# A change to a kernel

A Trainium2 kernel in raw Bass for eight cores. Each change is traced through the code before it is run; then its result is given, and at the end why.

## The inputs

From the reference program:

~~~python
kernel_name = 'mk_seq_postln_d1_jaxref_1024_e2bbf3'
def setup_inputs(seed: int = 0):
    np.random.seed(seed)
    _w = jnp.asarray
    def _L0_attn_setup():
        import jax, jax.numpy as jnp
        import numpy as np
        B, T, E, H = (1, 2048, 1024, 16)
        HD = E // H
        key = jax.random.key(seed)
        ks = jax.random.split(key, 8)
        s = 0.02
        mk = lambda k, sh: jax.random.normal(k, sh, jnp.float32) * s
        return {'x': jax.random.normal(ks[0], (B, T, E), jnp.float32), 'wq': mk(ks[1], (E, E)), 'bq': jnp.zeros((E,), jnp.float32), 'wk': mk(ks[2], (E, E)), 'bk': jnp.zeros((E,), jnp.float32), 'wv': mk(ks[3], (E, E)), 'bv': jnp.zeros((E,), jnp.float32), 'wg': mk(ks[4], (E, E)), 'bg': jnp.zeros((E,), jnp.float32), 'wo': mk(ks[5], (E, E)), 'bo': jnp.zeros((E,), jnp.float32), 'wd': mk(ks[6], (H, E)), 'bd': jnp.zeros((H,), jnp.float32), 'gamma': jnp.ones((E,), jnp.float32), 'beta': jnp.zeros((E,), jnp.float32)}
    _L0_attn_in = _L0_attn_setup()
    def _L0_ffn_setup():
        import jax, jax.numpy as jnp
        import numpy as np
        B, K, D = (128, 32, 1024)
        E = 32
        H = int(D * 0.25)
        def _rsqrt_uniform(key, shape, d):
            bound = d ** (-0.5)
            return jax.random.uniform(key, shape, jnp.float32, -bound, bound)
        key = jax.random.key(seed)
        ks = jax.random.split(key, 7)
        return {'x': jax.random.normal(ks[0], (B, K, D), jnp.float32), 'router_w': _rsqrt_uniform(ks[1], (E, D), D), 'router_b': _rsqrt_uniform(ks[2], (E,), D), 'weights1': _rsqrt_uniform(ks[3], (E, D, H), H), 'bias1': _rsqrt_uniform(ks[4], (E, H), H), 'weights2': _rsqrt_uniform(ks[5], (E, H, D), D), 'bias2': _rsqrt_uniform(ks[6], (E, D), D)}
    _L0_ffn_in = _L0_ffn_setup()
    _d = {
        "L0_attn_x": _L0_attn_in["x"],
        "L0_attn_wq": _L0_attn_in["wq"],
        "L0_attn_bq": _L0_attn_in["bq"],
        "L0_attn_wk": _L0_attn_in["wk"],
        "L0_attn_bk": _L0_attn_in["bk"],
        "L0_attn_wv": _L0_attn_in["wv"],
        "L0_attn_bv": _L0_attn_in["bv"],
        "L0_attn_wg": _L0_attn_in["wg"],
        "L0_attn_bg": _L0_attn_in["bg"],
        "L0_attn_wo": _L0_attn_in["wo"],
        "L0_attn_bo": _L0_attn_in["bo"],
        "L0_attn_wd": _L0_attn_in["wd"],
        "L0_attn_bd": _L0_attn_in["bd"],
        "L0_attn_gamma": _L0_attn_in["gamma"],
        "L0_attn_beta": _L0_attn_in["beta"],
        "L0_ffn_router_w": _L0_ffn_in["router_w"],
        "L0_ffn_router_b": _L0_ffn_in["router_b"],
        "L0_ffn_weights1": _L0_ffn_in["weights1"],
        "L0_ffn_bias1": _L0_ffn_in["bias1"],
        "L0_ffn_weights2": _L0_ffn_in["weights2"],
        "L0_ffn_bias2": _L0_ffn_in["bias2"],
    }
    _x0 = _d["L0_attn_x"]
    _d["L0_attn_x"] = jax.random.normal(jax.random.fold_in(jax.random.key(seed), 1), (8, 4096, 1024), dtype=_x0.dtype)
    del _x0
    return _d
~~~

## The kernel

This version passes the check below. Parts that the changes do not touch are left out, as marked.

~~~python
import math
import numpy as np
import concourse.bass as bass
import concourse.mybir as mybir
from concourse.bass_utils import run_bass_kernel_spmd
from concourse.bass import IndirectOffsetOnAxis
F32 = mybir.dt.float32
BF16 = mybir.dt.bfloat16
AF = mybir.ActivationFunctionType
ALU = mybir.AluOpType
AXX = mybir.AxisListType.X
D = 1024
H = 16
HD = 64
NE = 32
HF = 256
# ... lines 17 to 19 left out
SPE = 256
RP = 1028
# ... lines 22 to 179 left out
def host_constants(T):
    c = {}
    c["cIdent"] = np.eye(128, dtype=np.float32)
# ... lines 183 to 195 left out
    c["cJ"] = np.broadcast_to(np.arange(512, dtype=np.float32), (128, 512)).copy()
# ... lines 197 to 203 left out
    c["cEx"] = np.broadcast_to(ex, (128, 16)).copy()
# ... lines 205 to 212 left out
    c["cOnesB"] = np.ones((128, 128), dtype=np.float32)
    c["cRevE"] = np.broadcast_to(NE - np.arange(NE, dtype=np.float32), (128, NE)).copy()
    c["cIdF"] = np.eye(16, dtype=np.float32)
    c["cSc"] = np.broadcast_to(np.array([-5.0 * LN2C, 1e-5],
# ... lines 217 to 219 left out
CONST_SPECS = {
    "cIdent": (lambda T: [128, 128], BF16),
# ... lines 222 to 232 left out
    "cOnesB": (lambda T: [128, 128], BF16),
# ... lines 234 to 243 left out
    def take(self, shape, dt, align=None):
        n = int(np.prod(shape[1:]))
        if align:
            self.off = (self.off + align - 1) // align * align
        if dt in (F32, mybir.dt.int32, mybir.dt.uint32):
            if self.off % 2:
                self.off += 1
            n *= 2
        v = self.t[:shape[0], self.off:self.off + n]
        self.off += n
        assert self.off <= self.n, f"carve overflow {self.off} > {self.n}"
        if dt in (F32, mybir.dt.int32, mybir.dt.uint32):
            v = v.bitcast(dt)
        if len(shape) == 3:
            v = v.rearrange("p (a b) -> p a b", a=shape[1], b=shape[2])
        elif len(shape) == 4:
            v = v.rearrange("p (a b c) -> p a b c", a=shape[1], b=shape[2],
                            c=shape[3])
        return v
def build_program(T=4096, detect_races=True):
    nc = bass.Bass("TRN2", target_bir_lowering=False,
                   detect_race_conditions=detect_races)
    NTB = T // 512
    NQ4 = T // 1024
    NTC = T // 128
# ... lines 269 to 273 left out
    for b in ["bq", "bk", "bv", "bg", "bo", "gamma", "beta"]:
# ... lines 275 to 277 left out
    ap["rw"] = nc.dram_tensor("rw", [NE, D], F32, kind="ExternalInput").ap()
    ap["rb"] = nc.dram_tensor("rb", [NE], F32, kind="ExternalInput").ap()
    ap["w1"] = nc.dram_tensor("w1", [NE, D, HF], F32, kind="ExternalInput").ap()
    ap["b1"] = nc.dram_tensor("b1", [NE, HF], F32, kind="ExternalInput").ap()
    ap["w2"] = nc.dram_tensor("w2", [NE, HF, D], F32, kind="ExternalInput").ap()
    ap["b2"] = nc.dram_tensor("b2", [NE, D], F32, kind="ExternalInput").ap()
# ... lines 284 to 286 left out
    sc = {}
    sc["rw"] = nc.dram_tensor("rw_bf", [NE, D], BF16, kind="Internal").ap()
    sc["w1"] = nc.dram_tensor("w1_bf", [NE, D, HF], BF16, kind="Internal").ap()
    sc["w2"] = nc.dram_tensor("w2_bf", [NE, HF, D], BF16, kind="Internal").ap()
    sc["x"] = nc.dram_tensor("x_bf", [T, D], BF16, kind="Internal").ap()
    sc["b2"] = nc.dram_tensor("b2_bf", [NE, D], BF16, kind="Internal").ap()
    sc["gt"] = nc.dram_tensor("gt_sc", [D, T], BF16, kind="Internal").ap()
    sc["ot"] = nc.dram_tensor("ot_sc", [D, T], BF16, kind="Internal").ap()
    sc["xs"] = nc.dram_tensor("xs_sc", [NE * SPE + T, RP], BF16, kind="Internal").ap()
    from contextlib import ExitStack
    es = ExitStack()
    def sb(name, shape, dt):
        return es.enter_context(nc.sbuf_tensor(name, shape, dt))
    MEMN = 103936
    mem = sb("mem", [128, MEMN], BF16)
    cb = {}
    for name, (shfn, dt) in CONST_SPECS.items():
        if name in STREAMED_CONSTS:
            continue
        cb[name] = sb(name + "_s", shfn(T), dt)
# ... lines 307 to 313 stand in the diff
    gsum = sb("gsum", [128, 8, T // 512], F32)
    gsq = sb("gsq", [128, 8, T // 512], F32)
    gnsc = sb("gnsc", [128, 8], F32)
    gnbi = sb("gnbi", [128, 8], F32)
    smal = sb("smal", [128, 64], F32)
    NCONST = 16 * (len(cb) + 11)
    def sem(name):
        return es.enter_context(nc.semaphore(name))
    nc.const_aps.register(F32, -5.0 * LN2C, cb["cSc"][:, 0:1])
    nc.const_aps.register(F32, 1e-5, cb["cSc"][:, 1:2])
    NPR = H // 2
    plan = Plan(NPR, NTB)
    NT = plan.nt
    PER = NT // NPR
    TILES, ENTS, SEGS = plan.tiles, plan.entries, plan.segs
    esF = ExitStack()
    cv = Carver(mem, MEMN)
# ... lines 331 to 368 left out
    xsum = cv.take([128, 8, NTB], F32)
# ... lines 370 to 386 left out
    Sp = [esF.enter_context(nc.psum_tensor(f"S{i}", [128, 1024], F32)) for i in range(2)]
    od = esF.enter_context(nc.psum_tensor("od", [128, 1024], F32))
# ... lines 389 to 397 left out
    s_ffn = sem("ffn_staged")
# ... lines 399 to 447 left out
    UNITS = NPR * NTB
    XLAST = max(plan.turn[k] for k in plan.order if k[0] in ("K", "Q", "V", "G")) + 1
    U7 = UNITS - NTB
# ... lines 451 to 455 left out
    def norm_act(e, i):
        a, b = PARTS[i]
        e.wait_ge(s_gnv, i + 1)
        e.activation(out=gnl[:, a:b], in_=gnv[:, a:b], func=AF.Ln, bias=1e-5, scale=1.0
# ... lines 460 to 462 left out
    def gate(e, key):
# ... lines 464 to 467 left out
        e.activation(out=egt[:, :], in_=rg[k % 2][:, :], func=AF.Tanh,
                     bias=hbg[:, key[1]:key[1] + 1], scale=0.5).then_inc(s_ge, 1)
    with nc.Block("blkF") as blk:
        @blk.gpsimd
        def _(e):
# ... lines 473 to 480 left out
            def scale_v(p, tb):
# ... lines 482 to 484 left out
                e.tensor_tensor(vh[:, p % 2, 4 * tb:4 * tb + 4, :]
# ... lines 486 to 490 left out
                                .broadcast_to([128, 4, 2, 64]), ALU.mult).then_inc(s_vh, 1)
            def ffn(k):
                e_, cc = divmod(k, 10)
                if cc < 8:
                    e.dma_start(out=sc["w1"][e_, :, :].rearrange("(p c) f -> c p f", c=8)[cc],
                                in_=ap["w1"][e_, 128 * cc:128 * (cc + 1), :],
                                allow_slow_non_contiguous=True).then_inc(s_ffn, 16)
                else:
                    cc -= 8
                    e.dma_start(out=sc["w2"][e_, :, :].rearrange("(p c) f -> c p f", c=2)[cc],
                                in_=ap["w2"][e_, 128 * cc:128 * (cc + 1), :],
                                allow_slow_non_contiguous=True).then_inc(s_ffn, 16)
            NFF = 10 * NE
            NZ = (NE * SPE + T) // 128
            NX = T // 256
            e.memset(ztile[:, 0:1024], 0.0).then_inc(s_zt, 1)
            e.memset(ztile[:, 1024:1026].bitcast(mybir.dt.uint32), NOID).then_inc(s_zt, 1)
            e.memset(ztile[:, 1026:1028].bitcast(F32), -1.0).then_inc(s_zt, 1)
            e.dma_start(out=wdr[:, :], in_=ap["wd"][:, :]).then_inc(s_wd, 16)
            e.wait_ge(s_zt, 3)
            load_rows(0)
            load_rows(1)
            for tb in range(NTB):
                if tb >= 2:
                    e.wait_ge(s_xtr, 8 * (tb - 1))
                for ts_ in range(4):
                    r0 = 512 * tb + 128 * ts_
                    e.dma_start(out=xrow[:, tb % 2, ts_, :], in_=ap["x"][r0:r0 + 128, :]
                                ).then_inc(s_x[tb % 2], 16)
                if tb == 1:
# ... lines 521 to 528 stand in the diff
            load_rows(4)
            done, late = 0, len(plan.order) - EARLY - 120
            for i, key in enumerate(plan.order[EARLY:]):
                if key[0] in ("W", "O") and WNO[key] + 2 < len(WSEQ):
                    load_rows(WNO[key] + 2)
                elif key[0] == "V":
                    scale_v(key[1], key[2])
                while done < min(NFF + NZ + NX, (NFF + NZ + NX) * (i + 1) // late):
                    if done < NFF:
                        ffn(done)
                    elif done < NFF + NX:
                        r0 = 256 * (done - NFF)
                        e.dma_start(out=sc["x"][r0:r0 + 256, :], in_=ap["x"][r0:r0 + 256, :]
                                    ).then_inc(s_ffn, 16)
                    else:
                        z = done - NFF - NX
# ... lines 545 to 551 stand in the diff
            for name in cb:
                e.dma_start(out=cb[name][...], in_=ap[name][...]).then_inc(s_const, 16)
                nconst += 16
            for b in ["bq", "bk", "bv", "bg", "gamma", "beta"]:
                e.dma_start(out=pp[b][:, :], in_=ap[b].rearrange("(c p) -> p c", p=128),
                            allow_slow_non_contiguous=True).then_inc(s_const, 16)
                nconst += 16
            e.dma_start(out=bd_pp[:, :], in_=ap["bd"].rearrange("(p o) -> p o", o=1),
                        allow_slow_non_contiguous=True).then_inc(s_const, 16)
            for dst, name in ((cj5, "cJ"), (ckq, "cKQ"), (ckc, "cKC"), (cex, "cEx")):
                e.dma_start(out=dst[:, :], in_=ap[name][:, :]).then_inc(s_const, 16)
            nconst += 80
            assert nconst == NCONST
            e.dma_start(out=b1_pp[:, :, :], in_=ap["b1"].rearrange("e (h p) -> p e h", p=128),
                        allow_slow_non_contiguous=True).then_inc(s_b1, 16)
            def load_cs(g):
                if g >= 2:
                    e.wait_ge(s_kv, 2 * (g - 1))
                tb = g % NTB
# ... lines 571 to 574 left out
            def store_o(u):
                p, qt = divmod(u, NTB)
                e.wait_ge(s_on, u + 1)
                e.dma_start(out=sc["ot"][128 * p:128 * (p + 1), 512 * qt:512 * (qt + 1)],
# ... lines 579 to 581 left out
            for key in plan.order:
                if key[0] == "QR" and 8 * key[1] + key[2] + 2 < UNITS:
                    load_cs(8 * key[1] + key[2] + 2)
                elif key[0] == "G":
# ... lines 586 to 588 left out
                    e.dma_start(out=sc["gt"][128 * p:128 * (p + 1), 512 * tb:512 * (tb + 1)],
# ... lines 590 to 592 left out
                elif key == ("N", 0, 0):
# ... lines 594 to 598 left out
                    for j in range(NIT + 4):
# ... lines 600 to 602 left out
                        if j < NIT:
                            e.dma_start(out=ogb[:, j % 4, 0, :],
                                        in_=sc["ot"][128 * c:128 * (c + 1), q0:q0 + 1024]
                                        ).then_inc(s_ogl[j % 4], 16)
                        e.dma_start(out=ogb[:, j % 4, 1, :],
                                    in_=sc["gt"][128 * c:128 * (c + 1), q0:q0 + 1024]
# ... lines 609 to 613 left out
        def _(e):
# ... lines 615 to 617 left out
            def chunk(key, c):
# ... lines 619 to 623 left out
                if kind in ("W", "O"):
# ... lines 625 to 627 left out
                    for dc in range(4 * c, 4 * c + 4):
                        mm = e.transpose(rgb[k % 2][:, 128 * dc:128 * (dc + 1)],
                                         wrow[:, i % 2, 128 * dc:128 * (dc + 1)],
                                         cb["cIdent"][:, :])
                elif kind in ("K", "Q", "G"):
# ... lines 633 to 635 left out
                    mm = e.matmul(bank[:, :], wT[:, w, c, :], xT[:, c, 512 * tb:512 * (tb + 1)],
                                  start=(c == 0), stop=(c == 7))
                elif kind == "N":
                    a, b = PARTS[tb]
                    e.wait_ge(s_gns, tb + 1)
                    mm = e.matmul(bank[:, 0:2 * (b - a)], cb["cBlk"][:, :], gnr[:, :, a:b],
                                  start=True, stop=True)
                elif kind in ("KR", "QR"):
                    e.wait_ge(s_ring, plan.turn[kind[0], p, tb] + 1)
                    mm = e.matmul(bank[:, :], cb["cPerm"][:, :], qts[:, "KQ".index(kind[0]), :],
                                  start=True, stop=True)
                else:
# ... lines 648 to 650 left out
                    for dc in range(8):
                        mm = e.matmul(bank[:, 128 * c:128 * (c + 1)], xT[:, dc, t0:t0 + 128],
                                      wT[:, 2, dc, :], start=(dc == 0), stop=(dc == 7))
                if c == plan.chunks(key) - 1:
                    mm.then_inc(s_grp, 1)
# ... lines 656 to 660 left out
            def x_transposes(tb):
                e.wait_ge(s_x[tb % 2], 64 * (tb // 2 + 1))
                for dc in range(8):
# ... lines 664 to 666 left out
                    for ts_ in range(4):
                        mm = e.transpose(Spb[i % 4][:, 128 * ts_:128 * (ts_ + 1)],
                                         xrow[:, tb % 2, ts_, 128 * dc:128 * (dc + 1)],
                                         cb["cIdent"][:, :])
                    mm.then_inc(s_xtr, 1)
# ... lines 672 to 674 left out
            for tb in range(NTB):
                if tb + 1 < NTB:
# ... lines 677 to 682 left out
            for dc in range(8):
                mm = e.transpose(od[:, :].bitcast(BF16)[:, 16 * dc:16 * (dc + 1)],
                                 wdr[:, 128 * dc:128 * (dc + 1)], cb["cIdent"][0:16, 0:16])
            mm.then_inc(s_dp, 1)
            e.wait_ge(s_dv, 3)
            for dc in range(8):
                mm = e.matmul(od[0:16, 512:513], wdT[:, dc, :], xmb[:, dc:dc + 1],
                              start=(dc == 0), stop=(dc == 7))
            mm.then_inc(s_dp, 1)
            e.wait_ge(s_dv, 8)
            e.matmul(od[:, 0:16], on16[:, :], ldg[:, :], start=True, stop=True).then_inc(s_dp, 1)
            def entry_o(x):
# ... lines 695 to 698 left out
                mm = None
                for h in range(2):
                    mm = e.matmul(od[64 * h:64 * h + 64, c0:c1],
# ... lines 702 to 705 left out
                return mm
            def entry_d(x, quad, h, start, zero=False):
# ... lines 708 to 711 left out
                elif kind == 0:
                    st = cb["cOnesB"][:, 0:32]
                else:
                    st = wbf[:, 2 * p + h, kt:kt + 1].broadcast_to([128, 32])
# ... lines 716 to 724 left out
            for n in range(plan.nit):
                if n < NT:
# ... lines 727 to 731 left out
                    for h in range(2):
                        mm = e.matmul(Sp[n % 2][:, 512 * h:512 * (h + 1)],
# ... lines 734 to 736 left out
                    mm.then_inc(s_S, 1)
# ... lines 738 to 752 left out
                if plan.rows[n]:
# ... lines 754 to 757 left out
                    while x < x1:
                        if x + 1 < x1 and whole(x) and whole(x + 1):
                            for h in range(2):
                                entry_d(x, 0, h, x == s["first"])
                                mm = entry_d(x + 1, 1, h, not odd_open)
                            odd_open = True
                            x += 2
                        else:
                            for h in range(2):
                                mm = entry_d(x, 0, h, x == s["first"])
                            x += 1
                    if x1 - 1 == s["last"]:
                        if not odd_open:
                            for h in range(2):
                                mm = entry_d(s["first"], 1, h, True, zero=True)
                        mm.then_inc(s_seg, 1)
                if plan.sel_at[n]:
# ... lines 775 to 781 left out
                    e.matmul(rg[k % 2][:, :], cb["cSel"][:, :], dbf[:, :], start=True, stop=True
# ... lines 783 to 790 left out
        def _(e):
            for tb in range(NTB):
# ... lines 793 to 800 left out
            e.activation(out=dch[:, 4:5], in_=dch[:, 3:4], func=AF.Exp, bias=-5.0 * LN2C,
# ... lines 802 to 828 left out
        def _(e):
            def rope(p, tb, isq, dst):
# ... lines 831 to 844 left out
                e.tensor_tensor(dst[:, p % 2, 512 * tb:512 * (tb + 1)], rt1[:, :], rt2[:, :],
# ... lines 846 to 900 left out
            def read_segment(sg):
# ... lines 902 to 926 left out
                elif qt < 4:
# ... lines 928 to 934 left out
                    e.scalar_tensor_tensor(a2, a2, col, ejt[:, :].rearrange("p (o q) -> p o q", o=1)
                                           .broadcast_to([128, 2, 512]), ALU.mult, ALU.mult
# ... lines 937 to 955 left out
            def divide(u):
                p, qt = divmod(u, 8)
                e.wait_ge(s_rc, 4 * u + 4)
                if u >= U7:
                    dst = og[:, NPR - 1, 512 * qt:512 * (qt + 1)]
                    e.wait_ge(s_grp, XLAST)
                else:
                    dst = onb[:, u % 2, :]
# ... lines 964 to 966 left out
                e.scalar_tensor_tensor(dst, oacc[:, u % 2, 0:512], 1.0,
# ... lines 968 to 972 left out
                e.scalar_tensor_tensor(sqj[:, :], dst, 1.0, dst,
                                       ALU.mult, ALU.mult, accum_out=gsq[:, p, qt:qt + 1]
                                       ).then_inc(s_sqd, 1)
            def norm_sums(i):
                a, b = PARTS[i]
                bv = pp["bv"][:, a:b]
                e.wait_ge(s_sqd, NTB * b)
# ... lines 980 to 1005 left out
            def gated(j):
                c, q0 = j // 4, 1024 * (j % 4)
                dst = og[:, c, q0:q0 + 1024]
                own = j < NIT
                o = ogb[:, j % 4, 0, :] if own else dst
# ... lines 1011 to 1019 left out
                e.tensor_tensor(dst, o, ogb[:, j % 4, 1, :], ALU.mult).then_inc(s_ogm, 1)
# ... lines 1021 to 1031 left out
            e.wait_ge(s_xev, 8 * NTB)
# ... lines 1033 to 1045 left out
            e.tensor_scalar(ldg[:, :], cb["cIdF"][0:16, 0:16], dch[:, 6:7], None, ALU.mult
# ... lines 1047 to 1050 left out
            e.tensor_tensor(wcol[:, :, :],
                            ckc[:, :].rearrange("p (o k) -> p o k", o=1).broadcast_to([128, H, NKT]),
                            ldB[:, :].rearrange("p (h o) -> p h o", o=1).broadcast_to([128, H, NKT]),
# ... lines 1054 to 1061 left out
            e.tensor_tensor(ctab[:, :, :],
                            cex[:, :].rearrange("p (o k) -> p o k", o=1).broadcast_to([128, NPR, 16]),
                            ldp[:, :].rearrange("p (h o) -> p h o", o=1).broadcast_to([128, NPR, 16]),
# ... lines 1065 to 1098 left out
                    gated(OG_AT[n])
            norm_factors(1)
            for j in range(NIT, NIT + 4):
                gated(j)
    esF.close()
    esC = ExitStack()
    U32 = mybir.dt.uint32
    NXB = 4
    x0 = 8 * T + 4 * T
    x2v = mem[:, x0:x0 + NTC * RP].rearrange("p (t d) -> p t d", d=RP)
    cv = Carver(mem, MEMN)
    cv.off = x0 + NTC * RP
    xr = cv.take([128, 4, 1024], BF16)
    sln = cv.take([128, 3, 1024], F32)
# ... lines 1113 to 1120 stand in the diff
    lst = cv.take([128, 7, NTC], F32)
    mstat = cv.take([128, 16], F32)
    ssum = cv.take([128, 2, 2], F32)
    ssq = cv.take([128, 2, 2], F32)
    msk = cv.take([128, 32, NE], BF16)
    run = cv.take([128, 33, NE], BF16)
    rt_mx = cv.take([128, 8], F32)
    rt_eq = cv.take([128, 8, NE], F32)
    rt_val = cv.take([128, 8, NE], F32)
    rt_m = cv.take([128, 8], F32)
    rt_tmp = cv.take([128, 8, NE], F32)
    rt_r = cv.take([128, 8], F32)
    rt_e = cv.take([128, 8], F32)
    rt_ov = cv.take([128, 8], F32)
# ... lines 1135 to 1137 left out
    cvx = Carver(mem[:, x0:x0 + NTC * RP], NTC * RP)
# ... lines 1139 to 1144 left out
    WB = ([wsp[:, i, :, :] for i in (2, 3)]
          + [og[:, :, 512 * k:512 * (k + 1)] for k in range(NTB)]
          + [wsp[:, i, :, :] for i in (0, 1)])
    NWB = len(WB)
    def w1v(n):
        return WB[n % NWB][:, 0:4, :].rearrange("p c (o f) -> p c o f", o=2)
    def w2v(n):
        return WB[n % NWB][:, 4:8, :]
    pt = [esC.enter_context(nc.psum_tensor(f"pt{i}", [128, 1024], BF16)) for i in range(2)]
    ph = [esC.enter_context(nc.psum_tensor(f"ph{i}", [128, 512], F32)) for i in range(2)]
    pz = [esC.enter_context(nc.psum_tensor(f"pz{i}", [128, 1024], F32)) for i in range(2)]
    x2id = x2v[:, :, 1024:1026].bitcast(U32)
    x2ex = x2v[:, :, 1026:1028].bitcast(F32)
    BAT = [(0, 8), (8, 16), (16, 24), (24, 28), (28, 32)]
    RD0 = [1]
    for (t0, t1) in BAT:
# ... lines 1161 to 1166 stand in the diff
    s_res = sem("residual_added")
    s_lsq = sem("ln1_squared")
    s_lva = sem("ln1_variance_step")
    s_lsd = sem("ln1_deviation")
    s_lrs = sem("ln1_factors_step")
    s_x2 = sem("x2_normalised")
    s_tid = sem("token_ids_written")
    s_x2t = sem("x2T_transposed")
    s_x2e = sem("x2T_evacuated")
    s_lgt = sem("logits_done")
    s_rank = sem("ranks_done")
    s_rd = sem("router_step")
    s_cnt = sem("counts_pe")
    s_scat = sem("xs_scattered")
    s_w1l = [sem(f"w1_landed{i}") for i in range(NWB)]
    s_w2l = [sem(f"w2_landed{i}") for i in range(NWB)]
    s_b2l = sem("b2_landed")
    s_xsl = [sem(f"xs_landed{i}") for i in range(NXB)]
    s_xst = sem("xsT_transposed")
    s_xse = sem("xsT_evacuated")
    s_w1 = sem("w1_done")
    s_h = sem("h_relu")
    s_w2 = sem("w2_done")
    s_s1 = sem("y_plus_x")
    s_idc = sem("ids_copied")
    s_sq = sem("ln2_squared")
    s_va = sem("ln2_variance_step")
    s_sd = sem("ln2_deviation")
    s_rs = sem("ln2_factors_step")
    s_nm = sem("ln2_normalised")
    s_os = [sem(f"out_scattered{i}") for i in range(4)]
    nmean = mstat[:, 0:4].rearrange("p (a b) -> p a b", a=2)
    nvar = mstat[:, 4:8].rearrange("p (a b) -> p a b", a=2)
    nstd = mstat[:, 8:12].rearrange("p (a b) -> p a b", a=2)
    nbia = mstat[:, 12:16].rearrange("p (a b) -> p a b", a=2)
    nrst = smal[:, 0:4].rearrange("p (a b) -> p a b", a=2)
    def load_w(e, n):
        q = n % NWB
        if n >= NWB:
            e.wait_ge(s_w1, 2 * (n - NWB) + 2)
        e.dma_start(out=w1v(n), in_=sc["w1"][n, :, :].rearrange("(p c o) f -> p c o f", c=4, o=2)
                    ).then_inc(s_w1l[q], 16)
        if n >= NWB:
            e.wait_ge(s_w2, 2 * (n - NWB) + 2)
        e.dma_start(out=w2v(n),
                    in_=sc["w2"][n, :, :].rearrange("(p k) (h f) -> p (k h) f", k=2, h=2)
                    ).then_inc(s_w2l[q], 16)
    def load_x(e, n):
        if n >= NXB:
            e.wait_ge(s_s1, 2 * (n - NXB) + 2)
            e.wait_ge(s_idc, n - NXB + 1)
        e.dma_start(out=xsr[:, n % NXB, :, :],
                    in_=sc["xs"][SPE * n:SPE * (n + 1), :].rearrange("(b p) d -> p b d", p=128)
                    ).then_inc(s_xsl[n % NXB], 16)
    with nc.Block("blkT") as blk:
        @blk.sync
        def _(e):
            for t in range(NTC):
                if t >= 4:
                    e.wait_ge(s_res, t - 3)
                e.dma_start(out=xr[:, t % 4, :], in_=sc["x"][128 * t:128 * (t + 1), :]
                            ).then_inc(s_xr[t % 4], 16)
                if t == 3:
                    load_w(e, 0)
# ... lines 1231 to 1244 stand in the diff
                if n + NWB < NE:
                    load_w(e, n + NWB)
            for i in range(4):
                e.wait_ge(s_xr[i], 16 * (NTC // 4))
            for i in range(4):
# ... lines 1250 to 1259 stand in the diff
                          ).then_inc(s_tid, 1)
            e.wait_ge(s_tid, 1)
            for b, (t0, t1) in enumerate(BAT):
                e.wait_ge(s_rd, RD0[b + 1])
                for t in range(t0, t1):
                    e.indirect_dma_start(sc["xs"][:, :],
                                         IndirectOffsetOnAxis(idxall[:, t:t + 1], 0),
                                         x2v[:, t, :], None).then_inc(s_scat, 16)
            for m in range(NE):
                for b in range(2):
                    k = 2 * m + b
                    e.wait_ge(s_nm, k + 1)
                    e.wait_ge(s_idc, m + 1)
                    e.indirect_dma_start(out[:, :],
                                         IndirectOffsetOnAxis(ids[:, 2 * (m % NXB) + b:2 * (m % NXB) + b + 1], 0),
                                         oout[:, k % 4, :], None, bounds_check=last_row,
                                         oob_is_err=False).then_inc(s_os[k % 4], 16)
            for i in range(4):
                e.wait_ge(s_os[i], 16 * (2 * NE // 4))
        @blk.tensor
        def _(e):
            def project(t):
                if t >= 2:
                    e.wait_ge(s_res, t - 1)
                for c in range(8):
                    for nh in range(2):
                        e.matmul(pz[t % 2][:, 512 * nh:512 * (nh + 1)],
# ... lines 1287 to 1296 stand in the diff
                if t >= 2:
                    e.wait_ge(s_x2e, t - 1)
                for dc in range(8):
                    mm = e.transpose(pt[t % 2][:, 128 * dc:128 * (dc + 1)],
                                     x2v[:, t, 128 * dc:128 * (dc + 1)], cb["cIdent"][:, :])
                mm.then_inc(s_x2t, 1)
            def logits(t):
                b = [t0 <= t < t1 for (t0, t1) in BAT].index(True)
                if t == 0:
                    e.wait_ge(s_rw, 128)
                if t == BAT[b][0] and b >= 2:
                    e.wait_ge(s_rd, RD0[b - 1])
                e.wait_ge(s_x2e, t + 1)
                i = t - BAT[b][0]
# ... lines 1311 to 1318 stand in the diff
                e.wait_ge(s_rd, RD0[b] + 5 + t1 - t0)
                e.matmul(dst, cb["cLTs"][:, :], msk[:, t0:t1, :], start=True, stop=False)
                e.matmul(dst, cb["cOnesB"][:, :], run[:, t0:t1, :], start=False, stop=True
                         ).then_inc(s_rank, 1)
            def xst_group(n, g):
                i = 2 * n + g
                if i >= 2:
                    e.wait_ge(s_xse, i - 1)
                for dc in range(8):
                    mm = e.transpose(pt[g][:, 128 * dc:128 * (dc + 1)],
                                     xsr[:, n % NXB, g, 128 * dc:128 * (dc + 1)],
                                     cb["cIdent"][:, :])
                mm.then_inc(s_xst, 1)
            def second(m):
# ... lines 1333 to 1339 stand in the diff
                    for kc in range(2):
                        for nh in range(2):
                            e.matmul(pz[b][:, 512 * nh:512 * (nh + 1)],
                                     hts[:, m % 2, 256 * kc + 128 * b:256 * kc + 128 * (b + 1)],
                                     w2v(m)[:, 2 * kc + nh, :],
# ... lines 1345 to 1352 stand in the diff
                if s < NTC:
                    project(s)
                if 0 <= s - 3 < NTC:
                    x2_transposes(s - 3)
# ... lines 1357 to 1363 stand in the diff
            e.matmul(pz[0][:, 0:NE], cb["cOnesB"][:, :], run[:, 32, :],
                     start=True, stop=True).then_inc(s_cnt, 1)
            for n in range(NE):
                if n == 0:
                    e.wait_ge(s_xsl[0], 16)
                    xst_group(0, 0)
                    xst_group(0, 1)
                if n + 1 < NE:
                    e.wait_ge(s_xsl[(n + 1) % NXB], 16 * ((n + 1) // NXB + 1))
                    xst_group(n + 1, 0)
                    xst_group(n + 1, 1)
                e.wait_ge(s_xse, 2 * n + 2)
                e.wait_ge(s_w1l[n % NWB], 16 * (n // NWB + 1))
                if n >= 2:
                    e.wait_ge(s_h, 2 * (n - 1))
                for hh in range(2):
                    for dc in range(8):
                        mm = e.matmul(ph[n % 2][:, 256 * hh:256 * (hh + 1)],
                                      w1v(n)[:, dc // 2, dc % 2, 128 * hh:128 * (hh + 1)],
                                      xst[:, n % 2, dc, :], start=(dc == 0), stop=(dc == 7))
                    mm.then_inc(s_w1, 1)
# ... lines 1385 to 1390 left out
        def _(e):
            for dc in range(8):
                e.dma_start(out=rwt[:, dc, :], in_=sc["rw"][:, 128 * dc:128 * (dc + 1)],
# ... lines 1394 to 1400 left out
            def deviation1(t):
                e.wait_ge(s_lva, 2 * t + 2)
                e.activation(out=lst[:, 4, t:t + 1], in_=lst[:, 3, t:t + 1], func=AF.Sqrt,
                             bias=1e-5, scale=-1.0).then_inc(s_lsd, 1)
            def normalise1(t):
                e.wait_ge(s_lrs, 2 * t + 2)
                e.activation(out=x2v[:, t, 0:1024], in_=sln[:, t % 3, :], func=AF.Identity,
                             bias=lst[:, 6, t:t + 1], scale=lst[:, 5, t:t + 1]).then_inc(s_x2, 1)
            for s in range(NTC + 2):
                if s < NTC:
                    square1(s)
                if 0 <= s - 1 < NTC:
                    deviation1(s - 1)
                if 0 <= s - 2 < NTC:
# ... lines 1415 to 1425 left out
            def deviation(m):
# ... lines 1427 to 1429 left out
                e.activation(out=nstd[:, m % 2, :], in_=nvar[:, m % 2, :], func=AF.Sqrt,
                             bias=1e-5, scale=-1.0).then_inc(s_sd, 1)
            def normalise(m, b):
# ... lines 1433 to 1436 left out
                e.activation(out=oout[:, k % 4, :], in_=s1t[:, k % 4, :], func=AF.Identity,
                             bias=nbia[:, m % 2, b:b + 1], scale=nrst[:, m % 2, b:b + 1]
                             ).then_inc(s_nm, 1)
            for n in range(NE + 2):
                if n < NE:
# ... lines 1442 to 1444 left out
                    for hh in range(2):
                        e.activation(out=hts[:, n % 2, 256 * hh:256 * (hh + 1)],
                                     in_=ph[n % 2][:, 256 * hh:256 * (hh + 1)], func=AF.Relu,
                                     bias=b1_pp[:, n, hh:hh + 1], scale=1.0).then_inc(s_h, 1)
# ... lines 1449 to 1459 left out
        def _(e):
            def residual(t):
                e.wait_ge(s_op, t + 1)
                e.wait_ge(s_xr[t % 4], 16 * (t // 4 + 1))
                if t >= 3:
                    e.wait_ge(s_x2, t - 2)
                e.scalar_tensor_tensor(sln[:, t % 3, :], pz[t % 2][:, :], 1.0, xr[:, t % 4, :],
                                       ALU.mult, ALU.add, accum_out=lst[:, 0, t:t + 1]
                                       ).then_inc(s_res, 1)
# ... lines 1469 to 1483 left out
            def evac(t):
                e.wait_ge(s_x2t, t + 1)
                if t >= 2:
                    e.wait_ge(s_lgt, t - 1)
                e.tensor_copy(xt2[:, t % 2, :, :].rearrange("p a b -> p (a b)"), pt[t % 2][:, :]
                              ).then_inc(s_x2e, 1)
            def rev(n):
                return (cb["cRevE"][:, :].rearrange("p (o k) -> p o k", o=1)
                        .broadcast_to([128, n, NE]))
            def wide(v, n):
                return v.rearrange("p (t o) -> p t o", o=1).broadcast_to([128, n, NE])
            def masks(b):
                t0, t1 = BAT[b]
                n, r = t1 - t0, RD0[b]
                lg = ph[b % 2][:, 0:32 * n].rearrange("p (t k) -> p t k", k=NE)
                e.wait_ge(s_lgt, t1)
# ... lines 1500 to 1510 left out
                e.tensor_tensor(msk[:, t0:t1, :], rev(n), wide(rt_m[:, 0:n], n),
                                ALU.is_equal).then_inc(s_rd, 1)
                for t in range(t0, t1):
# ... lines 1514 to 1516 left out
            def slots(b):
                t0, t1 = BAT[b]
                n = t1 - t0
# ... lines 1520 to 1522 left out
                e.tensor_tensor(rt_tmp[:, 0:n, :], rk, msk[:, t0:t1, :], ALU.mult
# ... lines 1524 to 1529 left out
                e.tensor_copy(x2ex[:, t0:t1, :],
# ... lines 1531 to 1536 left out
                e.scalar_tensor_tensor(rt_df[:, 0:n], cb["cPCM"][:, t0:t1],
# ... lines 1538 to 1543 left out
                e.tensor_tensor(idxall[:, t0:t1], rt_sl[:, 0:n], rt_df[:, 0:n],
                                ALU.add).then_inc(s_rd, 1)
            def xevac(n):
                for g in range(2):
                    e.wait_ge(s_xst, 2 * n + g + 1)
                    if n >= 2 and g == 0:
                        e.wait_ge(s_w1, 2 * (n - 1))
                    e.tensor_copy(xst[:, n % 2, :, 128 * g:128 * (g + 1)],
                                  pt[g][:, :].rearrange("p (a b) -> p a b", a=8)
                                  ).then_inc(s_xse, 1)
            def summed(m, b):
                k = 2 * m + b
                e.wait_ge(s_w2, k + 1)
                if k >= 4:
                    e.wait_ge(s_nm, k - 3)
                e.scalar_tensor_tensor(s1t[:, k % 4, :], pz[b][:, :], 0.0,
                                       xsr[:, m % NXB, b, 0:1024], ALU.max, ALU.add,
# ... lines 1561 to 1578 stand in the diff
            e.wait_ge(s_rd, RD0[-1] + 1)
            e.tensor_copy(cnt_i[:, :], rt_c[:, :]).then_inc(s_rd, 1)
            xevac(0)
            for n in range(NE + 2):
                if n + 1 < NE:
                    xevac(n + 1)
                if n >= 2:
                    m = n - 2
                    e.wait_ge(s_sq, 2 * m + 2)
                    e.wait_ge(s_va, 3 * m + 2)
                    e.tensor_tensor(nvar[:, m % 2, :], nvar[:, m % 2, :], ssq[:, m % 2, :],
                                    ALU.subtract).then_inc(s_va, 1)
                if 1 <= n <= NE:
                    m = n - 1
# ... lines 1593 to 1647 left out
    with nc.Block("blkG") as blk:
        @blk.sync
        def _(e):
            over = e.value_load(cnt_i[0:1, 0:1])
            with e.If(over > SPE):
                e.sem_inc(g_free, 1)
                e.sem_inc(g_wf, 1)
                with e.Fori(0, T // 128) as i:
                    e.wait_ge(g_free, 1)
                    e.sem_inc(g_free, -1)
                    e.dma_start(out=xg, in_=sc["xs"][bass.ds(i * 128 + NE * SPE, 128), :]
                                ).then_inc(g_ld, 16)
                    with e.Fori(0, NE) as n:
                        e.wait_ge(g_wf, 1)
                        e.sem_inc(g_wf, -1)
                        e.dma_start(out=w1v(0),
                                    in_=sc["w1"][bass.ds(n, 1), :, :].rearrange(
                                        "o (p c z) f -> p (o c) z f", c=4, z=2)).then_inc(g_lw, 16)
# ... lines 1666 to 1672 stand in the diff
                                    ).then_inc(g_lw, 16)
        @blk.tensor
        def _(e):
            over = e.value_load(cnt_i[0:1, 0:1])
            with e.If(over > SPE):
                with e.Fori(0, T // 128) as i:
                    e.wait_ge(g_ld, 16)
                    e.sem_inc(g_ld, -16)
                    for dc in range(8):
                        mm = e.transpose(pt[0][:, 128 * dc:128 * (dc + 1)],
                                         xg[:, 128 * dc:128 * (dc + 1)], cb["cIdent"][:, :])
                    mm.then_inc(g_t, 1)
                    e.wait_ge(g_te, 1)
                    e.sem_inc(g_te, -1)
                    with e.Fori(0, NE) as n:
                        e.wait_ge(g_lw, 64)
                        e.sem_inc(g_lw, -64)
                        for hh in range(2):
                            for dc in range(8):
                                mm = e.matmul(ph[0][:, 128 * hh:128 * (hh + 1)],
                                              w1v(0)[:, dc // 2, dc % 2, 128 * hh:128 * (hh + 1)],
                                              xgT[:, dc, :], start=(dc == 0), stop=(dc == 7))
                        mm.then_inc(g_w1, 1)
                        e.wait_ge(g_h, 2)
                        e.sem_inc(g_h, -2)
                        for nh in range(2):
                            for kc in range(2):
                                e.matmul(pz[0][:, 512 * nh:512 * (nh + 1)],
                                         hg[:, 128 * kc:128 * (kc + 1)],
                                         w2v(0)[:, 2 * kc + nh, :],
# ... lines 1703 to 1709 stand in the diff
        def _(e):
            over = e.value_load(cnt_i[0:1, 0:1])
            with e.If(over > SPE):
                with e.Fori(0, T // 128) as i:
                    with e.Fori(0, NE) as n:
                        e.wait_ge(g_w1, 1)
                        e.sem_inc(g_w1, -1)
                        for hh in range(2):
                            e.activation(out=hg[:, 128 * hh:128 * (hh + 1)],
                                         in_=ph[0][:, 128 * hh:128 * (hh + 1)], func=AF.Relu,
                                         bias=gb1[:, hh:hh + 1], scale=1.0).then_inc(g_h, 1)
                    e.wait_ge(g_s1, 1)
                    e.sem_inc(g_s1, -1)
                    e.activation(out=junk[:, :], in_=gacc, func=AF.Square,
# ... lines 1724 to 1726 left out
                    e.activation(out=nstd[:, 0, 0:1], in_=nvar[:, 0, 0:1], func=AF.Sqrt,
                                 bias=1e-5, scale=-1.0).then_inc(g_sd, 1)
                    e.wait_ge(g_rs, 1)
                    e.sem_inc(g_rs, -1)
                    e.activation(out=oout[:, 0, :], in_=gacc, func=AF.Identity,
                                 bias=nbia[:, 0, 0:1], scale=nrst[:, 0, 0:1]).then_inc(g_nm, 1)
        @blk.vector
        def _(e):
# ... lines 1735 to 1738 left out
            with e.If(over > SPE):
                with e.Fori(0, T // 128) as i:
# ... lines 1741 to 1748 left out
                    with e.Fori(0, NE) as n:
# ... lines 1750 to 1756 left out
                        e.tensor_scalar(gtmp, pz[0][:, :], 0.0, gm, ALU.max, ALU.mult
# ... lines 1758 to 1801 left out
def make_in_maps(inputs, T=4096):
# ... lines 1803 to 1806 left out
    base = {
# ... lines 1808 to 1811 left out
        "wo": inputs["L0_attn_wo"], "bo": inputs["L0_attn_bo"],
        "wd": inputs["L0_attn_wd"], "bd": inputs["L0_attn_bd"],
        "gamma": inputs["L0_attn_gamma"], "beta": inputs["L0_attn_beta"],
        "rw": inputs["L0_ffn_router_w"], "rb": inputs["L0_ffn_router_b"],
        "w1": inputs["L0_ffn_weights1"], "b1": inputs["L0_ffn_bias1"],
        "w2": inputs["L0_ffn_weights2"], "b2": inputs["L0_ffn_bias2"],
# ... lines 1818 to 1834 left out
~~~

## The check

Each version is built for the chip and then run in the instruction-level simulator with its race detector on. The run must end, and the outputs must be finite and agree with the reference within bounds. A version can fail by a data race, a semaphore race, a deadlock, NaN or inf, wrong values, a read of memory that it has not written, or a refusal by the build. The simulator fills memory that was never written with NaN and refuses most reads of bytes that still belong to an earlier tile. The race detector takes semaphore waits and drains, with what follows from them, as order. Queue order serves between TensorE's matmuls and transposes, except in the row-tile case below; on another engine it does not order a compute instruction's write after an earlier compute instruction's read, whatever the distance. It also counts as data races, when nothing orders them, two engines on one PSUM bank and 32-partition quadrant, reads included; two matmuls from different row tiles of one tiling mode into one bank and quadrant; and two Pool instructions in which different Q7 cores both read or both write the same 16 partitions, the cores being counted from each operand's start partition. A wait on an engine's compute instruction covers its earlier compute instructions. Most reads of SBUF or PSUM bytes last written under another tensor's name are refused, padding included.

## Change 1, to the kernel above

~~~diff
--- before.py
+++ after.py
@@ -307,7 +307,6 @@
     pp = {}
     for b in ["bq", "bk", "bv", "bg", "gamma", "beta"]:
         pp[b] = sb(b + "_pp", [128, 8], F32)
-    rb_row = sb("rb_row", [1, NE], BF16)
     bd_pp = sb("bd_pp", [16, 1], F32)
     b1_pp = sb("b1_pp", [128, NE, 2], F32)
     ldB = sb("ldB", [128, 16], F32)
@@ -521,8 +520,6 @@
                     load_rows(2)
             e.dma_start(out=sc["rw"][:, :], in_=ap["rw"][:, :]).then_inc(s_ffn, 16)
             e.dma_start(out=sc["b2"][:, :], in_=ap["b2"][:, :]).then_inc(s_ffn, 16)
-            e.dma_start(out=rb_row[0:1, :], in_=ap["rb"].rearrange("(o d) -> o d", o=1)
-                        ).then_inc(s_ffn, 16)
             for tb in range(NTB):
                 scale_v(0, tb)
             load_rows(3)
@@ -545,7 +542,7 @@
                         e.dma_start(out=sc["xs"][128 * z:128 * (z + 1), :], in_=ztile[:, :]
                                     ).then_inc(s_ffn, 16)
                     done += 1
-            e.wait_ge(s_ffn, 16 * (3 + NFF + NX + NZ))
+            e.wait_ge(s_ffn, 16 * (2 + NFF + NX + NZ))
         @blk.sync
         def _(e):
             nconst = 0
@@ -1113,8 +1110,8 @@
     junk = cv.take([128, 1024], BF16)
     xt2 = cv.take([128, 2, 8, 128], BF16)
     rwt = cv.take([128, 8, NE], BF16)
-    b2all = cv.take([NE, 1024], BF16)
-    bo_row = cv.take([1, 1024], BF16)
+    bias = cv.take([128, 1024], BF16)
+    b2g = cv.take([1, 1024], BF16)
     idxall = cv.take([128, 32], U32)
     ids = cv.take([128, 2 * NXB], U32)
     cnt_i = cv.take([128, 1], mybir.dt.int32)
@@ -1161,6 +1158,7 @@
         RD0.append(RD0[-1] + 5 + (t1 - t0) + 9)
     RD_END = RD0[-1] + 2
     s_rw = sem("rwT_landed")
+    s_bz = sem("bias_zeroed")
     s_bo = sem("bo_landed")
     s_xr = [sem(f"xres_landed{i}") for i in range(4)]
     s_op = sem("outproj_done")
@@ -1231,14 +1229,11 @@
                     load_w(e, 1)
                 if t % 4 == 3 and t >= 7:
                     load_w(e, 2 + (t - 7) // 4)
-            for k in range(NTB - 1, NTB):
-                e.wait_ge(s_op, 4 * k + 4)
-                load_w(e, 2 + k)
-            load_w(e, NTB + 2)
-            load_w(e, NTB + 3)
             e.wait_ge(s_scat, 16 * NTC)
             for n in range(3):
                 load_x(e, n)
+            for n in range(NTB + 1, NWB):
+                load_w(e, n)
             for n in range(NE):
                 if n + 3 < NE:
                     load_x(e, n + 3)
@@ -1250,10 +1245,13 @@
                 e.wait_ge(s_os[i], 16 * (2 * NE // 4))
         @blk.gpsimd
         def _(e):
-            e.dma_start(out=bo_row[0:1, :], in_=ap["bo"].rearrange("(o d) -> o d", o=1)
+            e.memset(bias[:, :], 0.0).then_inc(s_bz, 1)
+            e.wait_ge(s_bz, 1)
+            e.dma_start(out=bias[NE:NE + 1, :], in_=ap["bo"].rearrange("(o d) -> o d", o=1)
                         ).then_inc(s_bo, 16)
-            e.dma_start(out=b2all[0:16, :], in_=ap["b2"][0:16, :]).then_inc(s_b2l, 16)
-            e.dma_start(out=b2all[16:32, :], in_=ap["b2"][16:32, :]).then_inc(s_b2l, 16)
+            e.dma_start(out=bias[NE + 1:NE + 2, 0:NE], in_=ap["rb"].rearrange("(o d) -> o d", o=1)
+                        ).then_inc(s_bo, 16)
+            e.dma_start(out=bias[0:NE, :], in_=ap["b2"][:, :]).then_inc(s_b2l, 16)
             last_row = e.alloc_register("last_row")
             e.reg_mov(last_row, T - 1)
             e.tensor_copy(x2id, cb["cPCM"][:, :].rearrange("p (t o) -> p t o", o=1)
@@ -1287,10 +1285,11 @@
                                  og[:, c, 128 * t:128 * (t + 1)],
                                  wot[:, c, 512 * nh:512 * (nh + 1)], start=(c == 0), stop=False)
                 if t == 0:
-                    e.wait_ge(s_bo, 16)
+                    e.wait_ge(s_bo, 32)
                 for nh in range(2):
-                    mm = e.matmul(pz[t % 2][:, 512 * nh:512 * (nh + 1)], cb["cOnesB"][0:1, :],
-                                  bo_row[0:1, 512 * nh:512 * (nh + 1)], start=False, stop=True)
+                    mm = e.matmul(pz[t % 2][:, 512 * nh:512 * (nh + 1)],
+                                  cb["cIdent"][:, NE:NE + 1].broadcast_to([128, 128]),
+                                  bias[:, 512 * nh:512 * (nh + 1)], start=False, stop=True)
                 mm.then_inc(s_op, 1)
             def x2_transposes(t):
                 e.wait_ge(s_x2, t + 1)
@@ -1311,8 +1310,8 @@
                 dst = ph[b % 2][:, 32 * i:32 * (i + 1)]
                 for dc in range(8):
                     e.matmul(dst, xt2[:, t % 2, dc, :], rwt[:, dc, :], start=(dc == 0), stop=False)
-                e.matmul(dst, cb["cOnesB"][0:1, :], rb_row[0:1, :],
-                         start=False, stop=True).then_inc(s_lgt, 1)
+                e.matmul(dst, cb["cIdent"][:, NE + 1:NE + 2].broadcast_to([128, 128]),
+                         bias[:, 0:NE], start=False, stop=True).then_inc(s_lgt, 1)
             def ranks(b):
                 t0, t1 = BAT[b]
                 dst = ph[b % 2][:, 256:256 + 32 * (t1 - t0)]
@@ -1333,7 +1332,7 @@
                 e.wait_ge(s_h, 2 * m + 2)
                 e.wait_ge(s_w2l[m % NWB], 16 * (m // NWB + 1))
                 if m == 0:
-                    e.wait_ge(s_b2l, 32)
+                    e.wait_ge(s_b2l, 16)
                 for b in range(2):
                     if m >= 1:
                         e.wait_ge(s_s1, 2 * (m - 1) + b + 1)
@@ -1345,8 +1344,8 @@
                                      start=(kc == 0), stop=False)
                     for nh in range(2):
                         mm = e.matmul(pz[b][:, 512 * nh:512 * (nh + 1)],
-                                      cb["cIdent"][0:NE, m:m + 1].broadcast_to([NE, 128]),
-                                      b2all[:, 512 * nh:512 * (nh + 1)],
+                                      cb["cIdent"][:, m:m + 1].broadcast_to([128, 128]),
+                                      bias[:, 512 * nh:512 * (nh + 1)],
                                       start=False, stop=True)
                     mm.then_inc(s_w2, 1)
             for s in range(NTC + 6):
@@ -1357,7 +1356,7 @@
                 if 0 <= s - 4 < NTC:
                     logits(s - 4)
                 for b, (t0, t1) in enumerate(BAT):
-                    if s == t1 + 4:
+                    if s == t1 + 5:
                         ranks(b)
             e.wait_ge(s_rd, RD0[-1])
             e.wait_ge(s_res, NTC)
@@ -1561,18 +1560,18 @@
                                        accum_out=ssum[:, m % 2, b:b + 1]).then_inc(s_s1, 1)
             e.memset(run[:, 0, :], 0.0).then_inc(s_rd, 1)
             for s in range(NTC + 7):
-                if s < NTC:
-                    residual(s)
+                if 0 <= s - 4 < NTC:
+                    evac(s - 4)
                 if 0 <= s - 1 < NTC:
                     variance1(s - 1)
                 if 0 <= s - 2 < NTC:
                     factors1(s - 2)
-                if 0 <= s - 4 < NTC:
-                    evac(s - 4)
+                if s < NTC:
+                    residual(s)
                 for b, (t0, t1) in enumerate(BAT):
                     if s == t1 + 4:
                         masks(b)
-                    if s == t1 + 5:
+                    if s == t1 + 6:
                         slots(b)
             e.wait_ge(s_cnt, 1)
             e.tensor_reduce(rt_c[:, :], pz[0][:, 0:NE], AXX, ALU.max).then_inc(s_rd, 1)
@@ -1666,7 +1665,7 @@
                         e.dma_start(out=w2v(0),
                                     in_=sc["w2"][bass.ds(n, 1), :, :].rearrange(
                                         "o (p k) (h f) -> p (o k h) f", k=2, h=2)).then_inc(g_lw, 16)
-                        e.dma_start(out=bo_row[0:1, :], in_=sc["b2"][bass.ds(n, 1), :]
+                        e.dma_start(out=b2g[0:1, :], in_=sc["b2"][bass.ds(n, 1), :]
                                     ).then_inc(g_lw, 16)
                         e.dma_start(out=gb1, in_=ap["b1"][bass.ds(n, 1), :].rearrange(
                             "o (h p) -> p (o h)", p=128), allow_slow_non_contiguous=True
@@ -1703,7 +1702,7 @@
                                          start=(kc == 0), stop=False)
                             mm = e.matmul(pz[0][:, 512 * nh:512 * (nh + 1)],
                                           cb["cOnesB"][0:1, :],
-                                          bo_row[0:1, 512 * nh:512 * (nh + 1)],
+                                          b2g[0:1, 512 * nh:512 * (nh + 1)],
                                           start=False, stop=True)
                         mm.then_inc(g_w2, 1)
         @blk.scalar
~~~

### Trace

1. The hunks in order.
 - `rb_row` [1, 32] BF16 is dropped.
 - Its Pool DMA in blkF, which incremented `s_ffn`, is dropped.
 - The final `s_ffn` wait uses 2 instead of 3.
 - `b2all` and `bo_row` become `bias` [128, 1024] and `b2g` [1, 1024].
 - Semaphore `s_bz` is new.
 - In the sync queue of blkT, loads of weight slots 9, 10 and 11 move behind the `s_scat` wait and `load_x` 0..2; the `s_op` wait goes.
 - On Pool, a memset of `bias` is followed by three DMAs into rows 32, 33 and 0..31, on `s_bo`, `s_bo` and `s_b2l`.
 - `project` waits for `s_bo` 32 and uses a K=128 bias matmul.
 - `logits` uses a K=128 bias matmul over `bias[:, 0:NE]`.
 - `second` waits for `s_b2l` 16 and uses K=128.
 - `ranks` moves from its old place to s == t1 + 5.
 - DVE's loop is reordered: evac first, residual last, slots at t1 + 6.
 - blkG uses `b2g` for `bo_row`, in the load and in the matmul.

2. `s_ffn` count. The remaining increments in the printed code are rw, b2, and the NFF + NX + NZ transfers, so 16 * (2 + NFF + NX + NZ) matches. The removed DMA was the third. The count closes.

3. Space. `b2all` took 1024 elements and `bo_row` took 1024; `bias` and `b2g` take 1024 each per partition. The total is unchanged, and `rb_row` frees a little more.

4. Sync queue. With NTB = 8, WB has 2 + 8 + 2 = 12 slots. In the t loop, t=7 loads slot 2, t=19 loads slot 5, and t=31 loads slot 8. Slot 8 is og block 6, read by `project(24..27)`; at t=31 the wait `s_res` >= 28 shows that residual(27) has finished, so project(27) has too. Does slot 9 (og block 7, tokens 28..31) lose its guard with `s_op`? It now follows `e.wait_ge(s_scat, 16 * NTC)`. Scattering waits for `s_rd` RD0[b + 1], which the slots of every batch raise; slots follow masks, which wait `s_lgt` >= t1, and logits(31) follows project(31) on the PE. Every earlier read of og is covered. Slots 10 and 11 were already loaded late. PE needs slot 9 only at n=9, and nothing on Pool or DVE before `s_scat` needs it. No cycle arises.

5. DVE against PE order. At step s the PE runs project(s), x2_transposes(s-3), logits(s-4); DVE runs evac(s-4), variance1(s-1), factors1(s-2), residual(s).
 - First trips: s=0 has project(0), then residual(0). At s=4, evac(0) needs `s_x2t` >= 1, from PE step 3. That transpose needs `s_x2` >= 1, fed by factors1(0) in DVE step 2. Good.
 - Middle, s=16: evac(12) needs transposes(12), PE step 15, and `s_lgt` >= 11, that is logits(10) from PE step 14. project(16) needs residual(14), DVE step 14. Both are earlier trips.
 - logits(12) at PE step 16 needs evac(12), which is now DVE's first work in step 16 and waits only on PE step 15.
 - Last, s=35: evac(31) needs transposes(31), PE step 34.

 There is no deadlock here.

6. Batches. masks(b) at DVE step t1+4 needs logits(t1-1), PE step t1+3. ranks(b) at PE step t1+5 needs the masks from DVE step t1+4, and slots(b) at t1+6 needs those ranks. The last batch has t1=32: masks at 36, ranks at 37 (PE range ends at 37), slots at 38 (DVE range ends at 38). `s_rd` order: slots(3) at 34 precede masks(4) at 36, so the RD0 arithmetic holds. logits(28) at PE step 32 waits for RD0[3], slots(2) at DVE step 30, which needs only projects up to 30. Bank `ph[b % 2]` is reused under that same wait. The schedule change is sound.

7. New operands. `cb["cIdent"][:, 32:33].broadcast_to([128, 128])` is a stationary BF16 column with step 0; it selects row 32 of `bias`, and column 33 selects row 33. Rows 34..127 are zero by the memset, so no NaN enters the sum, and the selected rows give bo and rb. The cast from F32 on a Pool-issued DMA is SWDGE, which the Trainium skill's DMA page allows. Values come out right provided the bytes are finite.

8. Who writes each byte of `bias`, and when, against each read? Pool:
 - `e.memset(bias[:, :], 0.0).then_inc(s_bz, 1)`, then `e.wait_ge(s_bz, 1)`. The three DMAs follow the memset in order.
 - row 32 DMA, `s_bo` += 16
 - row 33 DMA, `s_bo` += 16
 - `e.dma_start(out=bias[0:NE, :], ...).then_inc(s_b2l, 16)`

 The PE at t=0 has `e.wait_ge(s_bo, 32)`. Both `s_bo` DMAs must have landed, since 32 is their total, so that count has no ambiguity. The matmul after it has moving operand `bias[:, 512 * nh:512 * (nh + 1)]`: all 128 partitions, rows 0..31 among them. The b2 DMA writes rows 0..31 × 1024 columns. The PE's only printed wait on `s_b2l` is in `second` at m == 0, after all the projects and logits.

9. Does something else order the b2 write before project(0)? `s_bo` comes from DMAs issued ahead of the b2 transfer, and their landing says nothing of a later one. The skill's DMA page states that nothing orders DMAs across the 16 engines and that the completion semaphore is the ordering an author has. The reverse order (read, then write) is absent too: Pool waits for nothing from the PE before issuing the b2 DMA. The earlier code escaped this because `bo_row` and `b2all` were separate tiles. The zero weights in `cIdent` column 32 make the product harmless, but the access still touches those bytes.

10. `logits` has the same shape: `bias[:, 0:NE]` reads rows 0..31, columns 0..31, again without `s_b2l`. It too is unordered with the b2 DMA. `second` is ordered by `s_b2l` 16.

11. blkG: `b2g[0:1, :]` is written by the DMA on `g_lw` before the PE's wait for 64, and read under the same name. It closes.

12. Weighing. The slot and batch schedules, counts and space hold. The fault is the K=128 read of rows 0..31 in project(0), which meets the b2 DMA with no ordering in either direction, on every schedule. It comes early in blkT, before any other doubtful place. The values would likely be right, as the old bytes are zero or the new ones are finite, so the forecast is a race report on `bias` between the Pool-issued DMA and the TensorE matmul.

Verdict before the run: it fails with a data race (chance of passing: 4 in 100).

### Result

The version failed with a data race.

~~~text
RaceCondition: Single-core race (core 0)
READ(mem) without proper synchronization with prior op WRITE(mem) that updates b2_landed to 16, but this READ only waited on b2_landed >= 0. The prior op is SDMA packets on SWDGE queue 0 (qPoolDynamic) engines 0,1,2,3,4,5,6,7,8,9,10,11,12,13,14,15 (#509 on engine 0).
Prior Instruction I-31187 :  PL DMACopy out=[dt.bfloat16@mem_set+95616:[[103936, 32], [1, 1024]]] in=[dt.float32@b2_set:[[1024, 32], [1, 1024]]] queue=qPoolDynamic mode=Copy oob_is_err=True cce_op=AluOpType.bypass single_packet=False ant_dge_precooked=False  update:S[b2_landed]+=16
Current Instruction I-31475 :  PE Matmult out=[dt.float32@pz0_set:[[1024, 128], [1, 512]]] in=[dt.bfloat16@mem_set+95616:[[103936, 128], [1, 512]], dt.bfloat16@cIdent_s_set+32:[[128, 128], [0, 128]]] start_tensor_calc=False stop_tensor_calc=True tile_size=(128, 128) tile_position=(0, 0) 
~~~

## Trying a fix

Steps 8 to 10 already name this fault. The prior write is the Pool DMA of `b2`, I-31187, into 32 rows of `bias` at `mem`+95616; the PE matmul I-31475 reads 128 rows there, having waited for `b2_landed` >= 0. `project(0)` needs the wait for 16, which also covers `logits`.

~~~diff
--- before.py
+++ after.py
@@ -1287,4 +1287,5 @@
                 if t == 0:
                     e.wait_ge(s_bo, 32)
+                    e.wait_ge(s_b2l, 16)
                 for nh in range(2):
                     mm = e.matmul(pz[t % 2][:, 512 * nh:512 * (nh + 1)],
~~~

With `s_bo` at 32 and `s_b2l` at 16, all three DMAs into `bias` have landed before its first read, and the memset precedes them through `s_bz`. Later reads on the PE follow the same waits. The b2 DMA waits for nothing from the PE, so no cycle arises, and no count or space changes. The remaining risk is a hidden fault in the reordered DVE loop or the late weight loads; the printed waits order both. Chance of passing: 91 in 100.

The patched version passed the check.

The run confirms that a wait for `s_b2l` in `project` at t == 0 orders the b2 DMA before the reads of `bias`; the patched version was not run on a chip. It cures the fault and keeps the whole change. It gives up the overlap of that DMA with `project(0)`'s bias matmuls, and makes the wait in `second` redundant. Pool could instead issue the b2 DMA first and wait for it before the `bo` DMA.

## Why change 1 failed

The deciding rule is on the Trainium skill's DMA page: nothing orders DMAs across the 16 engines, and a DMA's full completion count is what shows that its data has landed. In the passing kernel `bo_row` and `b2all` were separate tiles, and of the two `project` read only `bo_row`.

A chip would likely give right values, though this was not run: the landed `s_bo` DMAs follow the memset, so rows 0..31 hold zeros or finite b2, and `cIdent` columns 32 (in `project`) and 33 (in `logits`) multiply them by zero.

The trace in hindsight. Steps 8 and 9 decided it, and both hold: they set the full-height read against the `s_bo` wait and found no order with the b2 DMA.

Step 10 names a second unordered read, in `logits`. The message does not name it, and the patched version lacks it because the new wait comes earlier on the PE. The patched version keeps the reordered DVE loop, the later `ranks` and `slots`, and the late loads of slots 9 to 11, so its pass agrees with steps 4 to 6 as far as the simulator goes. Step 12's view of the values was not tested on the failing version.

To carry over. When a one-row bias matmul becomes a full-height one over a tile shared by several DMAs, check that waits, direct or through another engine, order every DMA into any of the rows it reads before or after each read, including rows its weights multiply by zero.
